# A change to a kernel

A Trainium2 kernel in raw Bass. Each change is traced through the code before it is run; then its result is given, and at the end why.

## The inputs

From the reference program:

~~~python
kernel_name = 'mk_cond_seq_d1_seqx_r4_a2fa7e'
~~~

The reference program's inputs, by name, type and shape:

~~~text
x: float32 [2, 1024, 256]
cond_1024: float32 [2, 256]
mask_BxS_bk0: bool [2, 1024]
L0_cond_qkv_w: float32 [256, 768]
L0_cond_proj_w: float32 [256, 256]
L0_cond_proj_b: float32 [256]
L0_cond_fc1_w: float32 [256, 1024]
L0_cond_fc1_b: float32 [1024]
L0_cond_fc2_w: float32 [1024, 256]
L0_cond_fc2_b: float32 [256]
L0_cond_ada1_w: float32 [256, 256]
L0_cond_ada1_b: float32 [256]
L0_cond_ada2_w: float32 [256, 1536]
L0_cond_ada2_b: float32 [1536]
~~~

## The kernel

This version passes the check below. Parts that the changes do not touch are left out, as marked.

~~~python
from contextlib import ExitStack
import numpy as np
import concourse.bass as bass
from concourse import mybir
F32 = mybir.dt.float32
BF16 = mybir.dt.bfloat16
F32R = mybir.dt.float32r
I32 = mybir.dt.int32
U8 = mybir.dt.uint8
ALU = mybir.AluOpType
ACT = mybir.ActivationFunctionType
AX = mybir.AxisListType
NB, S, C, H = 2, 1024, 256, 16
D = C // H
FF = 4 * C
EPS = 1e-5
P = 128
KC = C // P
HC = P // D
T = NB * S
BLK = 512
KB = 256
NKB = S // KB
KEYS_FAST = KB
KT = KB // P
UNITS = NB * H // 4
QT = S // P
CHUNKS = 8
ROWS = 100
ONE_ROW, MAX_ROW = 96, 97
LEAD_USES = 28
SPLIT_LAG = 5
LAST_STEPS = 11
MASKED = 1.0e30
Q_PARTS = (0, 1, 2, 0, 1, 0)
K_PARTS = (0, 0, 0, 1, 1, 2)
def cond_block(nc, xT, x, cT, mask, mask_cols, ident, wqkv, wp, bp, w1, b1, w2, b2, wa1, ba1, wa2, ba2, out):
    mods_dram = nc.dram_tensor("modulation", (NB, 6 * C), F32, kind="Internal").ap()
    recip_dram = nc.dram_tensor("reciprocals", (4, HC, S), F32, kind="Internal").ap()
    ot_dram = nc.dram_tensor("attention_rows", (UNITS, P, S), F32, kind="Internal").ap()
    with ExitStack() as ctx:
        def sb(name, shape, dt):
            return ctx.enter_context(nc.sbuf_tensor(name, shape, dt))
        def sem(name):
            return ctx.enter_context(nc.semaphore(name))
        def view(region, at, shape, dt=F32):
            size = int(np.prod(shape)) * (1 if dt == F32 else 0.5)
            v = region[:, at:at + int(size)]
            if dt != F32:
                v = v.bitcast(dt)
            names = "abcd"[:len(shape)]
            if len(shape) > 1:
                v = v.rearrange(f"p ({' '.join(names)}) -> p {' '.join(names)}",
                                **{n: s for n, s in zip(names, shape)})
            return v
        r_ots = sb("r_ots", [P, 2 * S], F32)
        ots = view(r_ots, 0, [2, S])
        wa1s = view(r_ots, 0, [KC, C])
        mrow8 = r_ots[0:1, 1024:1536].bitcast(U8).rearrange("p (b s) -> p b s", b=NB)
        ones = r_ots[0:1, 1536:2048].bitcast(BF16)
        r_attn = sb("r_attn", [P, 4608], F32)
        attn = view(r_attn, 0, [4, S])
        wa2s = view(r_attn, 0, [KC, 6 * C])
        ba2s = view(r_attn, 3072, [6 * C])
        wqkvs = sb("wqkvs", [P, KC, 3 * C], F32)
        wps = sb("wps", [P, KC, C], F32)
        w1s = sb("w1s", [P, KC, FF], F32)
        w2s = sb("w2s", [P, FF // P, C], F32)
        cTs = sb("cTs", [P, KC, NB], F32)
        b1s = sb("b1s", [P, FF // P], F32)
        ba1s = sb("ba1s", [P, KC], F32)
# ... lines 72 to 77 left out
        identf = sb("identf", [P, P], F32)
        identb = sb("identb", [P, P], BF16)
        mask8 = sb("mask8", [P, NB * QT], U8)
        maskc = sb("maskc", [P, NB, QT], F32)
        maskb = sb("maskb", [P, NB, KT], F32)
        mbias = sb("mbias", [1, NB, S], BF16)
        flagf = sb("flagf", [1, 1], F32)
        flag = sb("flag", [1, 1], I32)
# ... lines 86 to 91 left out
        PS = ctx.enter_context(nc.psum_tensor("PS", [P, 8, BLK], F32))
# ... lines 93 to 96 left out
        with ExitStack() as first:
            def sb1(name, shape, dt):
                return first.enter_context(nc.sbuf_tensor(name, shape, dt))
# ... lines 100 to 124 left out
        hidl = sb("hidden_low", [P, FF // P, BLK], F32R)
        hid = sb("hidden", [P, 4, BLK], F32)
        fin = [sb("result0", [P, 4, C], F32), fin1]
        w_loaded, x_loaded = sem("w_loaded"), [sem(f"x_loaded{i}") for i in range(4)]
        mask_loaded, mlp_loaded = sem("mask_loaded"), sem("mlp_loaded")
        ada_loaded, ada2_loaded, ba2_loaded = sem("ada_loaded"), sem("ada2_loaded"), sem("ba2_loaded")
        consts = sem("consts")
        rows_dma = sem("rows_dma")
        proj_done, v_done = sem("proj_done"), sem("v_done")
        hi_done = sem("hi_done")
        rest_done, mid_done = sem("rest_done"), sem("mid_done")
        lo_done = sem("lo_done")
        v_evac = sem("v_evac")
        vmask_done = sem("vmask_done")
        q_dma, k_dma = [sem(f"q_dma{i}") for i in range(4)], [sem(f"k_dma{i}") for i in range(2)]
        ada1_done, ada2_done = sem("ada1_done"), sem("ada2_done")
        sil_exp = sem("sil_exp")
# ... lines 142 to 150 left out
        flag_step = sem("flag_step")
# ... lines 152 to 169 left out
        STEPS = UNITS * CHUNKS
        ITEMS = [("q", 0, 0, 0), ("q", 0, 0, 1), ("k", 0), ("k", 1), ("v", 0), ("v", 1), ("q", 0, 1, 0), ("q", 0, 1, 1),
                 ("q", 1, 0, 0), ("q", 1, 0, 1), ("q", 1, 1, 0), ("q", 1, 1, 1)]
        SPLITS = [it for it in ITEMS if it[0] != "v"]
        bank_of = {it: n % 8 for n, it in enumerate(ITEMS)}
        ITEMS_FIRST = 6
        WEIGHTS_AT = 33
        PROJECT_AT = (STEPS - 10, STEPS - 6)
        X1T_BANK = ((6, 6), (6, 7))
        N_Q = len(Q_PARTS) * 16
        G_KDMA = 16 * (KC * len(K_PARTS) + NB)
        def parts_of(item):
            if item[0] == "k":
                return ksp[:, item[1]]
            _, b, c, half = item
            return qsp[:, (2 * b + c) % 3, :, half * BLK:(half + 1) * BLK]
        USES = []
# ... lines 187 to 193 left out
        def uses_before(g):
            if g > STEPS - LAST_STEPS:
                return len(USES)
            return min(LEAD_USES + -(-(2 * QT + 1) * g // CHUNKS), len(USES) - 1)
        def chunk_of(k):
            return k // 4, k % 2, k // 2 % 2
        ORDER = [("item", 8), ("item", 9), ("ada1",), ("item", 10), ("item", 11), ("uses", 2), ("ada2", 0), ("uses", 5),
                 ("ada2", 1), ("uses", 5), ("ada2", 2), ("uses", LEAD_USES - 12)]
        assert sum(o[1] for o in ORDER if o[0] == "uses") == LEAD_USES
        ADA2_BANKS = (7, 0, 1)
        def walk(on_item, on_ada1, on_ada2, on_use):
            used = 0
            for what, *arg in ORDER:
                if what == "item":
                    on_item(arg[0])
                elif what == "ada1":
                    on_ada1()
                elif what == "ada2":
                    on_ada2(arg[0])
                else:
                    for _ in range(arg[0]):
                        on_use(used)
                        used += 1
        RECIP_AT = tuple(uses_before(16 * v + 25) for v in range(2))
        def weights(n):
            if n < 4:
                return [w[:, :, 2 * P * n:2 * P * (n + 1)] for w in (w1s, *w1p)]
            return [w[:, 2 * (n - 4):2 * (n - 3), :] for w in (w2s, *w2p)]
        def nothing(*_):
            pass
        block = ctx.enter_context(nc.Block())
        def sp_wait(signal, value):
            nc.sync.wait_ge(signal, value)
            nc.sync.sem_inc(sp_passed, 1)
        def general_sp(sp, xv, k_rows, load_rows):
            xg = xTs[:, :, 0:NB * KB].rearrange("p k (b t) -> p k b t", b=NB)
            def project(k, kb):
                for b in range(NB):
                    sp.dma_start(xg[:, :, b, :], xv[:, :, b, bass.ds(kb * KB, KB)]).then_inc(g_x, 16)
                sp_wait(g_lo, k + 1)
                for c in range(KC):
                    k_rows(c, g_kdma)
                for b in range(NB):
                    sp.dma_start(kst[ONE_ROW:ONE_ROW + 1, :, b, :],
                                 mbias[0:1, b:b + 1, bass.ds(kb * KB, KB)].to_broadcast([1, H, KB])).then_inc(g_kdma, 16)
                sp_wait(g_kdma, G_KDMA * (k + 1))
# ... lines 240 to 316 left out
        def general_dve(dve, split_maxima):
            def parts_of_k(k):
                dve.wait_ge(g_hi, k + 1)
                nc.vector.tensor_tensor(rest[:, :, :], PS[:, 0:2, :], ksp[:, :, 0, :], ALU.subtract).then_inc(g_rest, 1)
                dve.wait_ge(g_rest, k + 1)
                nc.vector.tensor_copy(ksp[:, :, 1, :], rest[:, :, :]).then_inc(g_mid, 1)
                dve.wait_ge(g_mid, k + 1)
                nc.vector.tensor_tensor(ksp[:, :, 2, :], rest[:, :, :], ksp[:, :, 1, :], ALU.subtract).then_inc(g_lo, 1)
# ... lines 325 to 347 left out
            with dve.Fori(0, NKB) as kb:
                parts_of_k(kb + NKB)
                nc.vector.tensor_copy(maskb[:, :, :], maskc[:, :, bass.ds(kb * KT, KT)]).then_inc(g_vcol, 1)
                dve.wait_ge(g_vcol, kb + 1)
                for b in range(NB):
# ... lines 353 to 360 left out
                with dve.Fori(0, UNITS) as u:
                    for half in range(2):
# ... lines 363 to 365 left out
                        nc.vector.tensor_tensor(ots[:, 1, BLK * half:BLK * (half + 1)], PS[:, 7, :],
                                                ots[:, 0, BLK * half:BLK * (half + 1)], ALU.add).then_inc(g_add, 1)
        def reciprocal_of(dve, v):
            dve.wait_ge(den_dma, 16 * v + 16)
            nc.vector.reciprocal(denom[:, :], denom[:, :]).then_inc(recip_done, 1)
        def split_maxima(eng, ops, src, at, signal, base):
            rs = nmrest[:, at, :]
            ops.tensor_copy(nmsp[:, at, 0, :], src).then_inc(signal, 1)
            eng.wait_ge(signal, base + 1)
            ops.tensor_tensor(rs, src, nmsp[:, at, 0, :], ALU.subtract).then_inc(signal, 1)
            eng.wait_ge(signal, base + 2)
            ops.tensor_copy(nmsp[:, at, 1, :], rs).then_inc(signal, 1)
            eng.wait_ge(signal, base + 3)
            ops.tensor_tensor(rs, rs, nmsp[:, at, 1, :], ALU.subtract).then_inc(signal, 1)
            eng.wait_ge(signal, base + 4)
            ops.tensor_copy(nmsp[:, at, 2, :], rs).then_inc(signal, 1)
        @block.sync
        def _(sp):
            sp.dma_start(wqkvs[:, :, :], wqkv.rearrange("(k p) n -> p k n", p=P)).then_inc(w_loaded, 16)
            xv = xT.rearrange("(k p) t -> p k t", p=P)
            for i in (0, 1, 3, 2):
                sp.dma_start(xTs[:, :, i * BLK:(i + 1) * BLK], xv[:, :, i * BLK:(i + 1) * BLK]).then_inc(x_loaded[i], 16)
            sp.wait_ge(consts, 2)
            for b in range(NB):
                sp.dma_start(kst[ONE_ROW:ONE_ROW + 1, :, b, :],
                             mbias[0:1, b:b + 1, S - KB:S].to_broadcast([1, H, KB])).then_inc(rows_dma, 16)
            sp.dma_start(kst[MAX_ROW:ROWS, :, :, :],
                         ones[0:1, None, :].to_broadcast([1, (ROWS - MAX_ROW) * H * NB * KB // S, S])).then_inc(rows_dma, 16)
            sp.dma_start(qst[ONE_ROW:ONE_ROW + 1, :, :],
                         ones[0:1, None, :].to_broadcast([1, UNITS * 4, S])).then_inc(rows_dma, 16)
            def stack_q(b, c):
                sp.wait_ge(lo_done, SPLITS.index(("q", b, c, 1)) + 1)
                for n, part in enumerate(Q_PARTS):
                    sp.dma_start(qst[D * n:D * (n + 1), H * b + HC * c:H * b + HC * (c + 1), :],
                                 qsp[:, (2 * b + c) % 3, part, :]).then_inc(q_dma[2 * b + c], 16)
            def k_rows(c, signal):
                for n, part in enumerate(K_PARTS):
                    sp.dma_start(kst[D * n:D * (n + 1), HC * c:HC * (c + 1), :, :],
                                 ksp[:, c, part, :].rearrange("p (b t) -> p b t", b=NB)).then_inc(signal, 16)
            def stack_k(c):
                sp.wait_ge(lo_done, SPLITS.index(("k", c)) + 1)
                k_rows(c, k_dma[c])
            stack_q(0, 0)
            stack_k(0)
            stack_q(0, 1)
            stack_k(1)
            sp.dma_start(ba2s[0:NB, :], ba2[None, :].to_broadcast([NB, 6 * C])).then_inc(ba2_loaded, 16)
            stack_q(1, 0)
            stack_q(1, 1)
            def mlp_loads():
                sp.dma_start(wps[:, :, :], wp.rearrange("(k p) n -> p k n", p=P)).then_inc(mlp_loaded, 16)
                sp.dma_start(bps[:, :], bp[None, :].to_broadcast([P, C])).then_inc(mlp_loaded, 16)
                sp.dma_start(w1s[:, :, :], w1.rearrange("(k p) n -> p k n", p=P)).then_inc(mlp_loaded, 16)
                sp.dma_start(b1s[:, :], b1).then_inc(mlp_loaded, 16)
                sp.dma_start(w2s[:, :, :], w2.rearrange("(k p) n -> p k n", p=P)).then_inc(mlp_loaded, 16)
                sp.dma_start(b2s[:, :], b2[None, :].to_broadcast([P, C])).then_inc(mlp_loaded, 16)
            xd = x.rearrange("(t p) c -> p t c", p=P)
            od = out.rearrange("(t p) c -> p t c", p=P)
            def load_x(t):
                sp.dma_start(xb[t % 2][:, :, :], xd[:, 4 * t:4 * t + 4, :]).then_inc(xb_loaded[t % 2], 16)
            def modulation():
                sp.wait_ge(mods_set, 7)
                sp.dma_start(mods_dram, mrows).then_inc(mrows_dma, 16)
                sp.wait_ge(mrows_dma, 16)
                sp.dma_start(mods[:, :, :, :].rearrange("p b m c -> p (b m c)"),
                             mods_dram.rearrange("b n -> (b n)")[None, :].to_broadcast([P, NB * 6 * C])).then_inc(mods_dma, 16)
            def stack_maxima(u):
                sp.wait_ge(red_done, use_of["transpose", u] + 1)
                sp.dma_start(qst[MAX_ROW:ROWS, 4 * u:4 * u + 4, :], nmT[:, u % 2, :]).then_inc(m_dma, 16)
            def rows_out(u):
                sp.wait_ge(ot_evac, 2 * u + 2)
                sp.dma_start(ot_dram[u, :, :], ots[:, u % 2, :]).then_inc(ot_dma[u % 2], 16)
            def load_rows(v, wait=sp.wait_ge):
                rows = ot_dram[bass.ds(2 * v, 2), :, :].rearrange("g (i r) t -> (g i) r t", r=2 * D)
                sp.dma_start(denom[:, :], rows[:, D, :].rearrange("h (s t) -> h s t", t=HC * S // P)).then_inc(den_dma, 16)
                sp.dma_start(numer[:, :], rows[:, 0:D, :]).then_inc(nd_dma, 16)
                wait(recip_done, v + 1)
                back = recip_dram[bass.ds(v, 1), :, :].rearrange("o h t -> (o h) t")
                sp.dma_start(back, denom[:, :]).then_inc(recip_dma, 16)
                wait(recip_dma, 16 * v + 16)
                sp.dma_start(recips[:, :], back[:, None, :].to_broadcast([HC, D, S])).then_inc(nd_dma, 16)
            with nc.sync.register("sp_flag") as r:
                sp.wait_ge(consts, 3)
                sp.reg_load(r, flag[0:1, 0:1])
                with sp.If_eq(r, 0):
                    stack_maxima(0)
# ... lines 452 to 489 left out
            sp.wait_ge(out_dma[1], 48)
        @block.gpsimd
        def _(pool):
            pool.wait_ge(consts, 4)
            for b in range(NB):
                for kt in range(KT):
                    col = maskc[:, b, QT - KT + kt:QT - KT + kt + 1]
                    last = nc.gpsimd.tensor_copy(vaug[:, 4 * b:4 * (b + 1), kt, :, D:2 * D],
                                                 col[:, :, None, None].to_broadcast([P, 4, 4, D]))
            last.then_inc(vmask_done, 1)
            def low_weights(n):
                pool.wait_ge(w_high, n + 1)
                w, high, low = weights(n)
                nc.gpsimd.tensor_tensor(low, w, high, ALU.subtract).then_inc(w_split, 1)
            def low_parts(n):
                pool.wait_ge(mid_done, n + 1)
                parts = parts_of(SPLITS[n])
                nc.gpsimd.tensor_tensor(parts[:, 2, :], rest[:, n % 2, :], parts[:, 1, :], ALU.subtract).then_inc(lo_done, 1)
            def add_bias(n):
                pool.wait_ge(ba2_loaded, 16)
                pool.wait_ge(mods_raw, n + 1)
                m = mrows[:, BLK * n:BLK * (n + 1)]
                nc.gpsimd.tensor_tensor(m, m, ba2s[0:NB, BLK * n:BLK * (n + 1)], ALU.add).then_inc(mods_set, 1)
            def split(u):
                at = u % 2
                pool.wait_ge(red_done, use_of["scores", u, QT - 1, 1] + 1)
                if u >= 2:
                    pool.wait_ge(mx_done, use_of["transpose", u - 2] + 1)
                split_maxima(pool, nc.gpsimd, nmax[:, at, :, :].rearrange("p i t -> p (i t)"), at, nm_split, 5 * u)
# ... lines 519 to 522 left out
            def fold():
                pool.wait_ge(mods_set, 3)
                for h0 in (0, 3):
                    gate = mrow[:, h0 + 2, :]
                    nc.gpsimd.tensor_tensor(mrow[:, h0, :], mrow[:, h0, :], gate, ALU.mult)
                    nc.gpsimd.tensor_tensor(mrow[:, h0 + 1, :], mrow[:, h0 + 1, :], gate, ALU.mult).then_inc(mods_set, 1)
                pool.wait_ge(mods_set, 5)
                for h0 in (0, 3):
                    nc.gpsimd.tensor_tensor(mrow[:, h0 + 1, :], mrow[:, h0 + 1, :], mrow[:, h0 + 2, :], ALU.add).then_inc(mods_set, 1)
            def normalise(v, n):
                pool.wait_ge(nd_dma, 32 * n)
                nc.gpsimd.tensor_tensor(attn[:, bass.ds(v, 1), :].rearrange("p o t -> p (o t)"),
                                        numer[:, :], recips[:, :], ALU.mult).then_inc(attn_ready, 1)
            def shift_x(t):
                if t == 0:
                    pool.wait_ge(mods_dma, 16)
                pool.wait_ge(xb_loaded[t % 2], 16 * (t // 2 + 1))
                nc.gpsimd.tensor_tensor(xb[t % 2][:, :, :], xb[t % 2][:, :, :],
                                        mods[:, t // 2, 0:1, :].to_broadcast([P, 4, C]), ALU.add).then_inc(xb_set, 1)
            def block_x1(t):
                pool.wait_ge(z1_done, t + 1)
                if t >= 2:
                    pool.wait_ge(resid_set, t - 1)
                nc.gpsimd.tensor_tensor(x1[t % 2][:, :, :], y1[:, :, :],
                                        mods[:, t // 2, 1:2, :].to_broadcast([P, 4, C]), ALU.mult).then_inc(x1_scaled, 1)
                pool.wait_ge(xb_set, t + 1)
                pool.wait_ge(x1_scaled, t)
                nc.gpsimd.tensor_tensor(x1[t % 2][:, :, :], x1[t % 2][:, :, :], xb[t % 2][:, :, :],
                                        ALU.add).then_inc(x1_done, 1)
            pool.wait_ge(v_evac, NB * KT)
            with nc.gpsimd.register("pool_flag") as r:
                pool.reg_load(r, flag[0:1, 0:1])
                with pool.If_eq(r, 0):
                    split(1)
# ... lines 557 to 574 left out
                with pool.If_ne(r, 0):
                    fold()
                    with pool.Fori(0, NKB) as kb:
                        with pool.Fori(0, UNITS) as u:
                            pool.wait_ge(g_vm, kb + 1)
                            src = vaug[:, bass.ds(u, 1), :, :, :].rearrange("p o k i d -> p (o k) (i d)")
                            nc.gpsimd.tensor_copy(vunit[:, :, :], src).then_inc(g_vu, 1)
                            pool.wait_ge(g_pv, CHUNKS * UNITS * kb + CHUNKS * u + CHUNKS)
                    with pool.Fori(0, 4) as v:
# ... lines 584 to 589 left out
            def residual(t):
                if t == 0:
                    pool.wait_ge(attn_ready, 4)
                if t >= 2:
                    pool.wait_ge(fin_done, t - 1)
                if t == 0:
                    pool.wait_ge(x1_first, 1)
                else:
                    pool.wait_ge(x1_done, t)
                nc.gpsimd.tensor_tensor(resid[t % 2][:, :, :], x1[t % 2][:, :, :],
                                        mods[:, t // 2, 3:4, :].to_broadcast([P, 4, C]), ALU.add).then_inc(resid_set, 1)
            def finish(t):
                pool.wait_ge(z2_done, t + 1)
                if t >= 2:
                    pool.wait_ge(out_dma[t % 2], 16)
                nc.gpsimd.tensor_tensor(fin[t % 2][:, :, :], y2[:, :, :],
                                        mods[:, t // 2, 4:5, :].to_broadcast([P, 4, C]), ALU.mult).then_inc(fin_scaled, 1)
                pool.wait_ge(fin_scaled, t + 1)
                pool.wait_ge(resid_set, t + 1)
                nc.gpsimd.tensor_tensor(fin[t % 2][:, :, :], fin[t % 2][:, :, :], resid[t % 2][:, :, :],
                                        ALU.add).then_inc(fin_done, 1)
# ... lines 611 to 617 left out
            finish(2)
        @block.tensor
        def _(pe):
            pe.wait_ge(w_loaded, 16)
            keys = xTs[:, :, :].rearrange("p k (b t) -> p k b t", b=NB)[:, :, :, S - KB:S]
            def item(n):
                it = ITEMS[n]
                if n >= 8:
                    pe.wait_ge(rest_done, SPLITS.index(ITEMS[n - 8]) + 1)
                bank = PS[:, n % 8, :]
                for k in range(KC):
                    if it[0] == "q":
                        _, b, c, half = it
                        pe.wait_ge(x_loaded[2 * b + half], 16)
                        last = nc.tensor.matmul(bank, wqkvs[:, k, P * c:P * (c + 1)],
                                                xTs[:, k, b * S + half * BLK:b * S + (half + 1) * BLK],
                                                start=k == 0, stop=k == KC - 1)
                    elif it[0] == "k":
                        c = it[1]
                        pe.wait_ge(x_loaded[1], 16)
                        pe.wait_ge(x_loaded[3], 16)
                        last = nc.tensor.matmul(bank.rearrange("p (b t) -> p b t", b=NB),
                                                wqkvs[:, k, C + P * c:C + P * (c + 1)],
                                                keys[:, k, :, :], start=k == 0, stop=k == KC - 1)
                if it[0] == "v":
                    b = it[1]
                    for kt in range(KT):
                        for k in range(KC):
                            last = nc.tensor.matmul(bank[:, kt * C:(kt + 1) * C], keys[:, k, b, P * kt:P * (kt + 1)],
                                                    wqkvs[:, k, 2 * C:3 * C], start=k == 0, stop=k == KC - 1)
                last.then_inc(v_done if it[0] == "v" else proj_done, 1)
            def ada1():
                pe.wait_ge(ada_loaded, 16 * 3)
                pe.wait_ge(rest_done, SPLITS.index(ITEMS[7]) + 1)
                for m in range(KC):
                    for k in range(KC):
                        last = nc.tensor.matmul(PS[:, 7, NB * m:NB * (m + 1)], wa1s[:, k, P * m:P * (m + 1)],
                                                cTs[:, k, :], start=k == 0, stop=k == KC - 1)
                last.then_inc(ada1_done, 1)
            def ada2(n):
                bank = ADA2_BANKS[n]
                if n == 0:
                    pe.wait_ge(ada2_loaded, 16)
                    pe.wait_ge(dve_step, 4)
                else:
                    pe.wait_ge(rest_done, SPLITS.index(ITEMS[8 + bank]) + 1)
                for k in range(KC):
                    last = nc.tensor.matmul(PS[0:NB, bank, :], sil[:, 2, NB * k:NB * (k + 1)],
                                            wa2s[:, k, BLK * n:BLK * (n + 1)], start=k == 0, stop=k == KC - 1)
                last.then_inc(ada2_done, 1)
            def at_head(ap, h):
                return ap[:, bass.ds(h, 1), :].rearrange("p o t -> p (o t)")
            def scores(bank, b, g, i, tile):
                return nc.tensor.matmul(bank, at_head(qst[0:MAX_ROW, :, P * tile:P * (tile + 1)], 16 * b + 4 * g + i),
                                        at_head(kst[0:MAX_ROW, :, b, :], 4 * g + i), start=True, stop=True)
            def scores_T(slot_, b, g, k):
                half, pr, kt = chunk_of(k)
                for i in range(2 * pr, 2 * pr + 2):
                    last = nc.tensor.matmul(PS[:, 2 * slot_ + i % 2, :],
                                            at_head(kst[0:ROWS, :, b, P * kt:P * (kt + 1)], 4 * g + i),
                                            at_head(qst[0:ROWS, :, BLK * half:BLK * (half + 1)], 16 * b + 4 * g + i),
                                            start=True, stop=True)
                return last
            def with_v(k, v_of):
                half, pr, kt = chunk_of(k)
                for i in range(2):
                    h = 2 * pr + i
                    last = nc.tensor.matmul(PS[32 * h:32 * (h + 1), 7, :], v_of(kt, h),
                                            probs[:, k % 4, i, :], start=kt == 0, stop=kt == KT - 1, tile_position=(0, 32 * h))
                return last
            def use(n):
                what, u, *rest_ = USES[n]
                if n == 0:
                    pe.wait_ge(v_evac, NB * KT)
                    pe.wait_ge(rest_done, SPLITS.index(ITEMS[6]) + 1)
                    pe.wait_ge(rows_dma, 64)
                if n >= 3:
                    pe.wait_ge(red_done, n - 2)
                if what == "transpose":
                    pe.wait_ge(nm_split, 5 * u + 5)
                    if u == 0:
                        pe.wait_ge(consts, 5)
                    last = nc.tensor.transpose(PS[0:96, 4 + n % 3, 0:P // 2].bitcast(BF16),
                                               nmsp[:, u % 2, :, :].rearrange("p s m -> p (s m)"), identb[:, :])
                else:
# ... lines 703 to 737 left out
            def products(g):
                u, k = g // CHUNKS, g % CHUNKS
                pe.wait_ge(exp_done, g + 2)
                if g == 0:
                    pe.wait_ge(vmask_done, 1)
                    pe.wait_ge(mods_raw, 1)
                if g % 4 == 0 and g:
                    pe.wait_ge(ot_evac, g // 4)
                for k_ in (k, k + 1):
                    last = with_v(k_, lambda kt, h: vaug[:, u, kt, h, :])
                last.then_inc(pv_done, 1)
# ... lines 749 to 775 left out
                item(n)
            walk(item, ada1, ada2, use)
            with nc.tensor.register("pe_flag") as r:
                pe.wait_ge(consts, 3)
                pe.reg_load(r, flag[0:1, 0:1])
                with pe.If_eq(r, 0):
                    for g in range(0, STEPS, 2):
# ... lines 783 to 791 left out
            def three_passes(out, a, b, start, stop):
                nc.tensor.matmul(out, a[0], b[0], start=start, stop=False)
                nc.tensor.matmul(out, a[0], b[1], start=False, stop=False)
                return nc.tensor.matmul(out, a[1], b[0], start=False, stop=stop)
            def fc1(t):
                pe.wait_ge(x1Tl_set, 2 * t + 2)
                for f in range(FF // P):
                    n = FF // P * t + f
                    if t == 0:
                        pe.wait_ge(w_split, f // 2 + 1)
                    if n >= 2:
                        pe.wait_ge(gelu_done, n - 1)
                    for c in range(KC):
                        last = three_passes(PS[:, f % 2, :], [w[:, c, P * f:P * (f + 1)] for w in w1p],
                                            (x1Th[:, c, :], x1Tl[:, c, :]), c == 0, c == KC - 1)
                    last.then_inc(fc1_mm, 1)
            def fc2(t):
                for tile in range(4):
                    if tile % 2 == 0 and t >= 1:
                        pe.wait_ge(y2_set, 2 * t - 1 + tile // 2)
                    for f in range(FF // P):
                        if tile == 0:
                            pe.wait_ge(hidl_set, FF // P * t + f + 1)
                        if t == 0 and tile == 0:
                            pe.wait_ge(w_split, 4 + f // 2 + 1)
                        last = three_passes(PS[:, 2 + tile // 2, C * (tile % 2):C * (tile % 2 + 1)],
                                            [h[:, f, P * tile:P * (tile + 1)] for h in (hidh, hidl)],
                                            [w[:, f, :] for w in w2p], f == 0, f == FF // P - 1)
                    if tile % 2:
                        last.then_inc(fc2_mm, 1)
# ... lines 822 to 829 left out
                fc2(t)
        @block.scalar
        def _(act):
            act.dma_start(mrow8[0:1, :, :], mask.rearrange("(o b) s -> o b s", o=1)).then_inc(mask_loaded, 16)
            act.dma_start(mask8[:, :], mask_cols).then_inc(mask_loaded, 16)
            act.dma_start(identf[:, :], ident).then_inc(mask_loaded, 16)
            act.dma_start(cTs[:, :, :], cT.rearrange("(k p) b -> p k b", p=P)).then_inc(ada_loaded, 16)
            act.dma_start(wa1s[:, :, :], wa1.rearrange("(k p) n -> p k n", p=P)).then_inc(ada_loaded, 16)
            act.dma_start(ba1s[:, :], ba1).then_inc(ada_loaded, 16)
            def from_bank(n):
                it = ITEMS[n]
                if it[0] == "v":
                    b = it[1]
                    act.wait_ge(v_done, b + 1)
                    act.wait_ge(consts, 4)
                    for kt in range(KT):
                        nc.scalar.activation(vaug[:, 4 * b:4 * (b + 1), kt, :, 0:D],
                                             PS[:, bank_of[it], C * kt:C * (kt + 1)].rearrange("p (g i d) -> p g i d", i=4, d=D),
                                             ACT.Copy, scale=maskc[:, b, QT - KT + kt:QT - KT + kt + 1]).then_inc(v_evac, 1)
                    return
                act.wait_ge(proj_done, SPLITS.index(it) + 1)
                if it[:3] == ("q", 1, 1):
                    act.wait_ge(q_dma[0], N_Q)
                nc.scalar.copy(parts_of(it)[:, 0, :], PS[:, bank_of[it], :]).then_inc(hi_done, 1)
            def silu_exp():
                act.wait_ge(dve_step, 1)
                nc.scalar.activation(sil[:, 1, :], sil[:, 0, :], ACT.Exp, scale=-1.0).then_inc(sil_exp, 1)
            def ada_out(n):
                act.wait_ge(ada2_done, n + 1)
                nc.scalar.copy(mrows[:, BLK * n:BLK * (n + 1)], PS[0:NB, ADA2_BANKS[n], :]).then_inc(mods_raw, 1)
            from_bank(0)
            act.dma_start(wa2s[:, :, :], wa2.rearrange("(k p) n -> p k n", p=P)).then_inc(ada2_loaded, 16)
            for n in range(1, 8):
                from_bank(n)
            walk(from_bank, silu_exp, ada_out, nothing)
            def exps(slot_, k, signal):
                nc.scalar.activation(probs[:, k % 4, :, :], PS[:, 2 * slot_:2 * slot_ + 2, :], ACT.Exp,
                                     scale=float(D) ** -0.5).then_inc(signal, 1)
            def warm_up():
                nc.scalar.activation(warm[:, :], b1s[:, 0:1], ACT.Gelu)
            def high_weights(n):
                if n == 0:
                    act.wait_ge(mlp_loaded, 16 * 6)
                w, high, _ = weights(n)
                nc.scalar.copy(high, w).then_inc(w_high, 1)
            def rows_out(q):
                u, half = q // 2, q % 2
                act.wait_ge(pv_done, 2 * q + 2)
                if half == 0 and u >= 2:
                    act.wait_ge(ot_dma[u % 2], 16 * (u // 2))
                nc.scalar.copy(ots[:, u % 2, BLK * half:BLK * (half + 1)], PS[:, 7, :]).then_inc(ot_evac, 1)
            def x1T_out(t, c):
                act.wait_ge(x1T_mm, 2 * t + c + 1)
                nc.scalar.copy(x1Th[:, c, :], PS[:, X1T_BANK[min(t, 1)][c], :]).then_inc(x1T_set, 1)
            with nc.scalar.register("act_flag") as r:
                act.wait_ge(consts, 3)
                act.reg_load(r, flag[0:1, 0:1])
                with act.If_eq(r, 0):
                    for g in range(STEPS):
# ... lines 889 to 900 left out
                with act.If_ne(r, 0):
                    def high_parts(k):
                        act.wait_ge(g_proj, k + 1)
                        nc.scalar.copy(ksp[:, :, 0, :], PS[:, 0:2, :]).then_inc(g_hi, 1)
                    with act.Fori(0, NKB) as kb:
                        high_parts(kb)
# ... lines 907 to 933 left out
        def _(dve):
            steps = [0]
            def step(ins):
                steps[0] += 1
                ins.then_inc(dve_step, 1)
                dve.wait_ge(dve_step, steps[0])
            dve.wait_ge(mask_loaded, 48)
            nc.vector.tensor_scalar(mbias[0:1, :, :], mrow8[0:1, :, :], MASKED, -MASKED, ALU.mult, ALU.add).then_inc(consts, 1)
            nc.vector.memset(ones[0:1, :], 1.0).then_inc(consts, 1)
            nc.vector.tensor_reduce(flagf[0:1, :], mrow8[0:1, :, 0:S - KEYS_FAST], AX.XY, ALU.max).then_inc(flag_step, 1)
            dve.wait_ge(flag_step, 1)
            nc.vector.tensor_copy(flag[0:1, :], flagf[0:1, :]).then_inc(consts, 1)
            nc.vector.tensor_copy(maskc[:, :, :], mask8[:, :].rearrange("p (b t) -> p b t", b=NB)).then_inc(consts, 1)
            nc.vector.tensor_copy(identb[:, :], identf[:, :]).then_inc(consts, 1)
            def rest_of(n):
                it = SPLITS[n]
                parts = parts_of(it)
                dve.wait_ge(hi_done, n + 1)
                if n >= 2:
                    dve.wait_ge(lo_done, n - 1)
                nc.vector.tensor_tensor(rest[:, n % 2, :], PS[:, bank_of[it], :], parts[:, 0, :],
                                        ALU.subtract).then_inc(rest_done, 1)
                dve.wait_ge(rest_done, n + 1)
                nc.vector.tensor_copy(parts[:, 1, :], rest[:, n % 2, :]).then_inc(mid_done, 1)
            def silu():
                dve.wait_ge(ada1_done, 1)
                dve.wait_ge(ada_loaded, 16 * 3)
                step(nc.vector.tensor_tensor(sil[:, 0, :].rearrange("p (k b) -> p k b", b=NB),
                                             PS[:, 7, 0:KC * NB].rearrange("p (k b) -> p k b", b=NB),
                                             ba1s[:, :, None].to_broadcast([P, KC, NB]), ALU.add))
                dve.wait_ge(sil_exp, 1)
                step(nc.vector.tensor_scalar_add(sil[:, 1, :], sil[:, 1, :], 1.0))
                step(nc.vector.reciprocal(sil[:, 1, :], sil[:, 1, :]))
                step(nc.vector.tensor_tensor(sil[:, 2, :], sil[:, 0, :], sil[:, 1, :], ALU.mult))
            def read_use(n):
# ... lines 969 to 974 left out
                else:
# ... lines 976 to 978 left out
                    nc.vector.tensor_reduce(nmax[:, u % 2, 2 * pr:2 * pr + 2, qt],
                                            PS[:, 4 + n % 3, :].rearrange("p (i t) -> p i t", i=2),
                                            AX.X, ALU.max, negate=True).then_inc(red_done, 1)
            for n in range(ITEMS_FIRST):
                rest_of(n)
            walk(lambda n: rest_of(SPLITS.index(ITEMS[n])), silu, nothing, read_use)
            def norm(t, half, banks, y, bias, mm, y_set, z_done, used, tiles=range(4)):
                if used and 0 in tiles:
                    dve.wait_ge(*used)
                part = slice(tiles[0], tiles[-1] + 1)
                for i in range(tiles[0] // 2, tiles[-1] // 2 + 1):
                    dve.wait_ge(mm, 2 * t + i + 1)
                    nc.vector.tensor_tensor(y[:, 2 * i:2 * i + 2, :],
                                            PS[:, banks + i, :].rearrange("p (t c) -> p t c", t=2),
                                            bias[:, None, :].to_broadcast([P, 2, C]), ALU.add).then_inc(y_set, 1)
                dve.wait_ge(y_set, 2 * t + tiles[-1] // 2 + 1)
                for i in tiles:
                    ins = nc.vector.bn_stats(stats[:, i, :], y[:, i, :])
                step(ins)
                for i in tiles:
                    ins = nc.vector.bn_aggr(mv[:, half, i, :], stats[:, i, :])
                step(ins)
                var, g, w, a = mv[:, half, part, 1], nwt[:, 0, part], nwt[:, 1, part], nwt[:, 2, part]
                step(nc.vector.tensor_scalar_add(a, var, EPS))
                step(nc.vector.tensor_scalar(w, a, -0.5, None, ALU.mult))
                step(nc.vector.tensor_single_scalar(nwt[:, 3, part].bitcast(I32), a.bitcast(I32), 1, ALU.logical_shift_right))
                step(nc.vector.tensor_scalar(g.bitcast(I32), nwt[:, 3, part].bitcast(I32), -1.0, float(0x5F3759DF), ALU.mult, ALU.add))
                for _ in range(3):
                    step(nc.vector.tensor_tensor(a, g, g, ALU.mult))
                    step(nc.vector.tensor_tensor(a, a, w, ALU.mult))
                    step(nc.vector.scalar_tensor_tensor(g, a, 1.5, g, ALU.add, ALU.mult))
                for i in tiles:
                    ins = nc.vector.tensor_scalar(y[:, i, :], y[:, i, :], mv[:, half, i, 0:1], nwt[:, 0, i:i + 1],
                                                  ALU.subtract, ALU.mult)
                ins.then_inc(z_done, 1)
            def first_x1():
                dve.wait_ge(mods_dma, 16)
                dve.wait_ge(z1_done, 1)
                step(nc.vector.tensor_tensor(x1[0][:, :, :], y1[:, :, :],
                                             mods[:, 0, 1:2, :].to_broadcast([P, 4, C]), ALU.mult))
                dve.wait_ge(xb_set, 1)
                nc.vector.tensor_tensor(x1[0][:, :, :], x1[0][:, :, :], xb[0][:, :, :], ALU.add).then_inc(x1_first, 1)
            def x1T_low(t):
                for c in range(KC):
                    dve.wait_ge(x1T_set, 2 * t + c + 1)
                    nc.vector.tensor_tensor(x1Tl[:, c, :], PS[:, X1T_BANK[min(t, 1)][c], :], x1Th[:, c, :],
                                            ALU.subtract).then_inc(x1Tl_set, 1)
            def hidden_low(t):
                for f in range(FF // P):
                    n = FF // P * t + f
                    dve.wait_ge(gelu_done, n + 1)
                    nc.vector.tensor_tensor(hidl[:, f, :], hid[:, n % 4, :], hidh[:, f, :], ALU.subtract).then_inc(hidl_set, 1)
            def norm1(t):
                if t == 0:
                    dve.wait_ge(mlp_loaded, 16 * 6)
                norm(t, 0, 4, y1, bps, y1_mm, y1_set, z1_done, None if t < 2 else (x1_scaled, t - 1))
            def norm2(t):
                norm(t, 1, 2, y2, b2s, fc2_mm, y2_set, z2_done, (fin_scaled, t) if t else None)
            with nc.vector.register("dve_flag") as r:
                dve.wait_ge(consts, 3)
                dve.reg_load(r, flag[0:1, 0:1])
                before = steps[0]
                with dve.If_eq(r, 0):
# ... lines 1042 to 1081 left out
INPUTS = ("xT", "x", "cT", "mask", "mask_cols", "ident", "wqkv", "wp", "bp", "w1", "b1", "w2", "b2", "wa1", "ba1", "wa2", "ba2")
def kernel(x, cond_1024, mask_BxS_bk0, L0_cond_qkv_w, L0_cond_proj_w, L0_cond_proj_b, L0_cond_fc1_w, L0_cond_fc1_b,
# ... lines 1084 to 1087 left out
    mask = np.asarray(mask_BxS_bk0)
    qkv = np.asarray(L0_cond_qkv_w)
# ... lines 1090 to 1099 left out
    aps = [nc.dram_tensor(f"in_{n}", arrays[n].shape, mybir.dt.from_np(arrays[n].dtype), kind="ExternalInput").ap()
           for n in INPUTS]
    result = nc.dram_tensor("result", (T, C), F32, kind="ExternalOutput").ap()
# ... lines 1103 to 1106 left out
~~~

## The check

Each version is built for the chip and then run in the instruction-level simulator with its race detector on. The run must end, and the outputs must be finite and agree with the reference within bounds. A version can fail by a data race, a semaphore race, a deadlock, NaN or inf, wrong values, a read of memory that it has not written, or a refusal by the build. The simulator fills memory that was never written with NaN and refuses most reads of bytes that still belong to an earlier tile. The race detector takes semaphore waits and drains, with what follows from them, as order. Queue order serves between TensorE's matmuls and transposes, except in the row-tile case below; on another engine it does not order a compute instruction's write after an earlier compute instruction's read, whatever the distance. It also counts as data races, when nothing orders them, two engines on one PSUM bank and 32-partition quadrant, reads included; two matmuls from different row tiles of one tiling mode into one bank and quadrant; and two Pool instructions in which different Q7 cores both read or both write the same 16 partitions, the cores being counted from each operand's start partition. A wait on an engine's compute instruction covers its earlier compute instructions. Most reads of SBUF or PSUM bytes last written under another tensor's name are refused, padding included.

## Change 1, to the kernel above

~~~diff
--- before.py
+++ after.py
@@ -29,6 +29,7 @@
 ROWS = 100
 ONE_ROW, MAX_ROW = 96, 97
 LEAD_USES = 28
+WARM_UP = 9
 SPLIT_LAG = 5
 LAST_STEPS = 11
 MASKED = 1.0e30
@@ -125,9 +126,11 @@
         hidl = sb("hidden_low", [P, FF // P, BLK], F32R)
         hid = sb("hidden", [P, 4, BLK], F32)
         fin = [sb("result0", [P, 4, C], F32), fin1]
-        w_loaded, x_loaded = sem("w_loaded"), [sem(f"x_loaded{i}") for i in range(4)]
+        w_loaded, x_loaded = [sem(f"w_loaded{i}") for i in range(3)], [sem(f"x_loaded{i}") for i in range(4)]
+        mrow_loaded = sem("mrow_loaded")
         mask_loaded, mlp_loaded = sem("mask_loaded"), sem("mlp_loaded")
         ada_loaded, ada2_loaded, ba2_loaded = sem("ada_loaded"), sem("ada2_loaded"), sem("ba2_loaded")
+        zeros_set = sem("zeros_set")
         consts = sem("consts")
         rows_dma = sem("rows_dma")
         proj_done, v_done = sem("proj_done"), sem("v_done")
@@ -135,7 +138,6 @@
         rest_done, mid_done = sem("rest_done"), sem("mid_done")
         lo_done = sem("lo_done")
         v_evac = sem("v_evac")
-        vmask_done = sem("vmask_done")
         q_dma, k_dma = [sem(f"q_dma{i}") for i in range(4)], [sem(f"k_dma{i}") for i in range(2)]
         ada1_done, ada2_done = sem("ada1_done"), sem("ada2_done")
         sil_exp = sem("sil_exp")
@@ -197,8 +199,8 @@
             return min(LEAD_USES + -(-(2 * QT + 1) * g // CHUNKS), len(USES) - 1)
         def chunk_of(k):
             return k // 4, k % 2, k // 2 % 2
-        ORDER = [("item", 8), ("item", 9), ("ada1",), ("item", 10), ("item", 11), ("uses", 2), ("ada2", 0), ("uses", 5),
-                 ("ada2", 1), ("uses", 5), ("ada2", 2), ("uses", LEAD_USES - 12)]
+        ORDER = [("item", 8), ("ada1",), ("item", 9), ("uses", 2), ("item", 10), ("uses", 4), ("item", 11), ("uses", 4),
+                 ("ada2", 0), ("uses", 4), ("ada2", 1), ("uses", 4), ("ada2", 2), ("uses", LEAD_USES - 18)]
         assert sum(o[1] for o in ORDER if o[0] == "uses") == LEAD_USES
         ADA2_BANKS = (7, 0, 1)
         def walk(on_item, on_ada1, on_ada2, on_use):
@@ -381,10 +383,21 @@
             ops.tensor_copy(nmsp[:, at, 2, :], rs).then_inc(signal, 1)
         @block.sync
         def _(sp):
-            sp.dma_start(wqkvs[:, :, :], wqkv.rearrange("(k p) n -> p k n", p=P)).then_inc(w_loaded, 16)
+            wv = wqkv.rearrange("(k p) n -> p k n", p=P)
             xv = xT.rearrange("(k p) t -> p k t", p=P)
-            for i in (0, 1, 3, 2):
+            def load_w(i):
+                sp.dma_start(wqkvs[:, :, C * i:C * (i + 1)], wv[:, :, C * i:C * (i + 1)]).then_inc(w_loaded[i], 16)
+            def load_block(i):
                 sp.dma_start(xTs[:, :, i * BLK:(i + 1) * BLK], xv[:, :, i * BLK:(i + 1) * BLK]).then_inc(x_loaded[i], 16)
+            load_w(0)
+            load_block(0)
+            load_block(1)
+            load_w(1)
+            load_block(3)
+            load_w(2)
+            load_block(2)
+            sp.dma_start(mask8[:, :], mask_cols).then_inc(mask_loaded, 16)
+            sp.dma_start(identf[:, :], ident).then_inc(mask_loaded, 16)
             sp.wait_ge(consts, 2)
             for b in range(NB):
                 sp.dma_start(kst[ONE_ROW:ONE_ROW + 1, :, b, :],
@@ -393,6 +406,9 @@
                          ones[0:1, None, :].to_broadcast([1, (ROWS - MAX_ROW) * H * NB * KB // S, S])).then_inc(rows_dma, 16)
             sp.dma_start(qst[ONE_ROW:ONE_ROW + 1, :, :],
                          ones[0:1, None, :].to_broadcast([1, UNITS * 4, S])).then_inc(rows_dma, 16)
+            sp.dma_start(cTs[:, :, :], cT.rearrange("(k p) b -> p k b", p=P)).then_inc(ada_loaded, 16)
+            sp.dma_start(wa1s[:, :, :], wa1.rearrange("(k p) n -> p k n", p=P)).then_inc(ada_loaded, 16)
+            sp.dma_start(ba1s[:, :], ba1).then_inc(ada_loaded, 16)
             def stack_q(b, c):
                 sp.wait_ge(lo_done, SPLITS.index(("q", b, c, 1)) + 1)
                 for n, part in enumerate(Q_PARTS):
@@ -407,6 +423,7 @@
                 k_rows(c, k_dma[c])
             stack_q(0, 0)
             stack_k(0)
+            sp.dma_start(wa2s[:, :, :], wa2.rearrange("(k p) n -> p k n", p=P)).then_inc(ada2_loaded, 16)
             stack_q(0, 1)
             stack_k(1)
             sp.dma_start(ba2s[0:NB, :], ba2[None, :].to_broadcast([NB, 6 * C])).then_inc(ba2_loaded, 16)
@@ -445,7 +462,7 @@
                 wait(recip_dma, 16 * v + 16)
                 sp.dma_start(recips[:, :], back[:, None, :].to_broadcast([HC, D, S])).then_inc(nd_dma, 16)
             with nc.sync.register("sp_flag") as r:
-                sp.wait_ge(consts, 3)
+                sp.wait_ge(consts, 5)
                 sp.reg_load(r, flag[0:1, 0:1])
                 with sp.If_eq(r, 0):
                     stack_maxima(0)
@@ -490,13 +507,6 @@
             sp.wait_ge(out_dma[1], 48)
         @block.gpsimd
         def _(pool):
-            pool.wait_ge(consts, 4)
-            for b in range(NB):
-                for kt in range(KT):
-                    col = maskc[:, b, QT - KT + kt:QT - KT + kt + 1]
-                    last = nc.gpsimd.tensor_copy(vaug[:, 4 * b:4 * (b + 1), kt, :, D:2 * D],
-                                                 col[:, :, None, None].to_broadcast([P, 4, 4, D]))
-            last.then_inc(vmask_done, 1)
             def low_weights(n):
                 pool.wait_ge(w_high, n + 1)
                 w, high, low = weights(n)
@@ -550,6 +560,7 @@
                 nc.gpsimd.tensor_tensor(x1[t % 2][:, :, :], x1[t % 2][:, :, :], xb[t % 2][:, :, :],
                                         ALU.add).then_inc(x1_done, 1)
             pool.wait_ge(v_evac, NB * KT)
+            pool.wait_ge(consts, 5)
             with nc.gpsimd.register("pool_flag") as r:
                 pool.reg_load(r, flag[0:1, 0:1])
                 with pool.If_eq(r, 0):
@@ -618,10 +629,13 @@
             finish(2)
         @block.tensor
         def _(pe):
-            pe.wait_ge(w_loaded, 16)
             keys = xTs[:, :, :].rearrange("p k (b t) -> p k b t", b=NB)[:, :, :, S - KB:S]
+            pe.wait_ge(zeros_set, 1)
+            for _ in range(WARM_UP):
+                nc.tensor.matmul(PS[:, 7, :], qst[:, 0, 0:P], qst[:, 0, 0:BLK], start=True, stop=True)
             def item(n):
                 it = ITEMS[n]
+                pe.wait_ge(w_loaded["qkv".index(it[0])], 16)
                 if n >= 8:
                     pe.wait_ge(rest_done, SPLITS.index(ITEMS[n - 8]) + 1)
                 bank = PS[:, n % 8, :]
@@ -696,7 +710,7 @@
                 if what == "transpose":
                     pe.wait_ge(nm_split, 5 * u + 5)
                     if u == 0:
-                        pe.wait_ge(consts, 5)
+                        pe.wait_ge(consts, 4)
                     last = nc.tensor.transpose(PS[0:96, 4 + n % 3, 0:P // 2].bitcast(BF16),
                                                nmsp[:, u % 2, :, :].rearrange("p s m -> p (s m)"), identb[:, :])
                 else:
@@ -739,7 +753,7 @@
                 u, k = g // CHUNKS, g % CHUNKS
                 pe.wait_ge(exp_done, g + 2)
                 if g == 0:
-                    pe.wait_ge(vmask_done, 1)
+                    pe.wait_ge(v_evac, NB * KT)
                     pe.wait_ge(mods_raw, 1)
                 if g % 4 == 0 and g:
                     pe.wait_ge(ot_evac, g // 4)
@@ -776,7 +790,7 @@
                 item(n)
             walk(item, ada1, ada2, use)
             with nc.tensor.register("pe_flag") as r:
-                pe.wait_ge(consts, 3)
+                pe.wait_ge(consts, 5)
                 pe.reg_load(r, flag[0:1, 0:1])
                 with pe.If_eq(r, 0):
                     for g in range(0, STEPS, 2):
@@ -830,19 +844,17 @@
                 fc2(t)
         @block.scalar
         def _(act):
-            act.dma_start(mrow8[0:1, :, :], mask.rearrange("(o b) s -> o b s", o=1)).then_inc(mask_loaded, 16)
-            act.dma_start(mask8[:, :], mask_cols).then_inc(mask_loaded, 16)
-            act.dma_start(identf[:, :], ident).then_inc(mask_loaded, 16)
-            act.dma_start(cTs[:, :, :], cT.rearrange("(k p) b -> p k b", p=P)).then_inc(ada_loaded, 16)
-            act.dma_start(wa1s[:, :, :], wa1.rearrange("(k p) n -> p k n", p=P)).then_inc(ada_loaded, 16)
-            act.dma_start(ba1s[:, :], ba1).then_inc(ada_loaded, 16)
+            act.dma_start(mrow8[0:1, :, :], mask.rearrange("(o b) s -> o b s", o=1)).then_inc(mrow_loaded, 16)
             def from_bank(n):
                 it = ITEMS[n]
                 if it[0] == "v":
                     b = it[1]
                     act.wait_ge(v_done, b + 1)
-                    act.wait_ge(consts, 4)
+                    act.wait_ge(consts, 3)
                     for kt in range(KT):
+                        col = maskc[:, b, QT - KT + kt:QT - KT + kt + 1]
+                        nc.scalar.copy(vaug[:, 4 * b:4 * (b + 1), kt, :, D:2 * D],
+                                       col[:, :, None, None].to_broadcast([P, 4, 4, D]))
                         nc.scalar.activation(vaug[:, 4 * b:4 * (b + 1), kt, :, 0:D],
                                              PS[:, bank_of[it], C * kt:C * (kt + 1)].rearrange("p (g i d) -> p g i d", i=4, d=D),
                                              ACT.Copy, scale=maskc[:, b, QT - KT + kt:QT - KT + kt + 1]).then_inc(v_evac, 1)
@@ -858,7 +870,6 @@
                 act.wait_ge(ada2_done, n + 1)
                 nc.scalar.copy(mrows[:, BLK * n:BLK * (n + 1)], PS[0:NB, ADA2_BANKS[n], :]).then_inc(mods_raw, 1)
             from_bank(0)
-            act.dma_start(wa2s[:, :, :], wa2.rearrange("(k p) n -> p k n", p=P)).then_inc(ada2_loaded, 16)
             for n in range(1, 8):
                 from_bank(n)
             walk(from_bank, silu_exp, ada_out, nothing)
@@ -882,7 +893,7 @@
                 act.wait_ge(x1T_mm, 2 * t + c + 1)
                 nc.scalar.copy(x1Th[:, c, :], PS[:, X1T_BANK[min(t, 1)][c], :]).then_inc(x1T_set, 1)
             with nc.scalar.register("act_flag") as r:
-                act.wait_ge(consts, 3)
+                act.wait_ge(consts, 5)
                 act.reg_load(r, flag[0:1, 0:1])
                 with act.If_eq(r, 0):
                     for g in range(STEPS):
@@ -937,14 +948,18 @@
                 steps[0] += 1
                 ins.then_inc(dve_step, 1)
                 dve.wait_ge(dve_step, steps[0])
-            dve.wait_ge(mask_loaded, 48)
+            nc.vector.memset(qst[:, 0, 0:BLK], 0.0).then_inc(zeros_set, 1)
+            nc.vector.memset(ones[0:1, :], 1.0).then_inc(consts, 1)
+            dve.wait_ge(mrow_loaded, 16)
             nc.vector.tensor_scalar(mbias[0:1, :, :], mrow8[0:1, :, :], MASKED, -MASKED, ALU.mult, ALU.add).then_inc(consts, 1)
-            nc.vector.memset(ones[0:1, :], 1.0).then_inc(consts, 1)
-            nc.vector.tensor_reduce(flagf[0:1, :], mrow8[0:1, :, 0:S - KEYS_FAST], AX.XY, ALU.max).then_inc(flag_step, 1)
-            dve.wait_ge(flag_step, 1)
-            nc.vector.tensor_copy(flag[0:1, :], flagf[0:1, :]).then_inc(consts, 1)
-            nc.vector.tensor_copy(maskc[:, :, :], mask8[:, :].rearrange("p (b t) -> p b t", b=NB)).then_inc(consts, 1)
-            nc.vector.tensor_copy(identb[:, :], identf[:, :]).then_inc(consts, 1)
+            def masks():
+                dve.wait_ge(mask_loaded, 32)
+                nc.vector.tensor_copy(maskc[:, :, :], mask8[:, :].rearrange("p (b t) -> p b t", b=NB)).then_inc(consts, 1)
+                nc.vector.tensor_copy(identb[:, :], identf[:, :]).then_inc(consts, 1)
+            def set_flag():
+                nc.vector.tensor_reduce(flagf[0:1, :], mrow8[0:1, :, 0:S - KEYS_FAST], AX.XY, ALU.max).then_inc(flag_step, 1)
+                dve.wait_ge(flag_step, 1)
+                nc.vector.tensor_copy(flag[0:1, :], flagf[0:1, :]).then_inc(consts, 1)
             def rest_of(n):
                 it = SPLITS[n]
                 parts = parts_of(it)
@@ -981,6 +996,10 @@
                                             AX.X, ALU.max, negate=True).then_inc(red_done, 1)
             for n in range(ITEMS_FIRST):
                 rest_of(n)
+                if n == 1:
+                    masks()
+                if n == 3:
+                    set_flag()
             walk(lambda n: rest_of(SPLITS.index(ITEMS[n])), silu, nothing, read_use)
             def norm(t, half, banks, y, bias, mm, y_set, z_done, used, tiles=range(4)):
                 if used and 0 in tiles:
@@ -1035,7 +1054,7 @@
             def norm2(t):
                 norm(t, 1, 2, y2, b2s, fc2_mm, y2_set, z2_done, (fin_scaled, t) if t else None)
             with nc.vector.register("dve_flag") as r:
-                dve.wait_ge(consts, 3)
+                dve.wait_ge(consts, 5)
                 dve.reg_load(r, flag[0:1, 0:1])
                 before = steps[0]
                 with dve.If_eq(r, 0):
~~~

### Trace

1. Hunks in order.
- `WARM_UP = 9` is added.
- `w_loaded` becomes a list of three. `mrow_loaded` and `zeros_set` are new, and `vmask_done` goes.
- `ORDER` interleaves uses, items, `ada1` and `ada2` differently.
- SP: the `wqkvs` load is split in three. `mask8`, `identf`, `cTs`, `wa1s`, `ba1s` and `wa2s` move to SP.
- Flag waits go from `consts` 3 to 5 on SP, PE, ACT and DVE. Pool gains a wait of 5.
- Pool loses the `vaug` mask columns, and ACT gains them in `from_bank`.
- PE: nine warm-up matmuls read `qst[:, 0, ...]` into bank 7. `item` waits on its own weight slice. The transpose waits `consts` 4, and `products` waits `v_evac`.
- DVE: a memset of `qst[:, 0, 0:BLK]` is added, the constants are reordered, and `masks()` and `set_flag()` run between `rest_of` calls.

2. Numbering of `consts`. All five increments come from DVE, in this order: `ones` memset 1, `mbias` 2, `maskc` 3, `identb` 4, `flag` 5. SP needs `ones` and `mbias` and waits 2. `from_bank` reads `maskc` and waits 3. The transpose reads `identb` and waits 4. Register loads read `flag` and wait 5. Each number names the right producer.

3. Split weights. `wqkvs[:, :, C * i:C * (i + 1)]` with i = 0, 1, 2 gives columns 0–255, 256–511 and 512–767. `"qkv".index(it[0])` gives 0, 1, 2. A q item reads P*c to P*(c+1), at most 256. A k item reads C + P*c upwards, and a v item reads 2C to 3C. Each has its own semaphore and waits for the full 16. `keys` needs blocks 1 and 3, and the k items that precede v on PE wait for both. Closed.

4. `mask_loaded` receives two DMAs of 16, and DVE waits 32, which is the full total. `ada_loaded` receives three and the waits stay at 48. `ada2_loaded` receives one. No partial count is used. `mrow8` has its own semaphore and is waited for before `mbias`.

5. Does moving `wa1s` break `r_ots`? `wa1s` takes columns 0–511, `mrow8` 1024–1535 and `ones` 1536–2047. They are disjoint. ACT's later copies into `ots[:, 1, :]` cover `mrow8` and `ones`. ACT now waits `consts` 5, so the flag reduction is over, and the first use on PE waits `rows_dma` 64, before the products those copies depend on. Closed.

6. Mask columns on ACT. `nc.scalar.copy(vaug[..., D:2 * D], ...)` writes columns 16–31 and the activation writes 0–15, so the two do not overlap. The source is SBUF `maskc`, legal for ScalarE. `v_evac` sits on the later activation, and a wait on it covers the earlier copy. `products` waits `v_evac` at 4, as does Pool. Closed.

7. Can the new order deadlock? DVE runs `rest_of(0)` and `rest_of(1)`, which need `hi_done` 1 and 2 from items 0 and 1, then `masks()`, whose DMAs stand on SP before any wait. So `consts` reaches 3 before ACT needs it at item 4. `set_flag()` waits only on DVE's own reduction. In `walk`, PE does item 8, `ada1`, item 9, then two uses. ACT does bank 8, `silu_exp`, bank 9. DVE does the rest of 8, `silu`, the rest of 9. `silu` needs `sil_exp`, which needs `dve_step` 1, set by `silu`'s first step. `ada1` needs `ada_loaded`, issued by SP after `consts` 2. No cycle is printed. The bodies of `use` and `read_use` and Pool's calls of `low_parts` and `split` are partly left out.

8. `ada2(0)` uses bank 7 after `dve_step` 4, so the `silu` read of bank 7 is over. `ada2(1)` and `ada2(2)` use banks 0 and 1 and wait for `rest_done` of items 8 and 9. Uses rotate through banks 4 to 6. Use counts: 2+4+4+4+4+10 = 28, equal to `LEAD_USES`. Closed.

9. Warm-up matmuls. They write `PS[:, 7, :]`, 512 fp32 columns, one bank. The next writer of bank 7 is item 7, also on PE, and its readers wait `proj_done`. The memset of `qst` precedes them through `zeros_set`, so no unwritten byte is read in the range. There is no bank conflict.

10. Who writes the bytes of `qst` that the warm-up reads? The operands are `qst[:, 0, 0:P]` and `qst[:, 0, 0:BLK]`: every partition of `qst`, head 0, columns 0–511. The declaration is left out, but `scores_T` reads `qst[0:ROWS, ...]` with ROWS = 100, so partition 96 is included. Three printed groups of DMAs write head 0.
 - `stack_q(0, 0)` writes rows 0–95 after `lo_done`. That follows `mid_done`, `rest_done`, `hi_done` and `proj_done`, whose matmul comes after the warm-up on PE. Ordered.
 - `stack_maxima(0)` writes rows 97–99 after `red_done`, likewise after PE work. Ordered.
 - `sp.dma_start(qst[ONE_ROW:ONE_ROW + 1, :, :], ...)` writes row 96, all 32 heads, columns 0–1023.

11. What orders that third DMA after the warm-up reads? SP's only preceding wait is `sp.wait_ge(consts, 2)`. The printed SP code from its start to this DMA contains no other. `consts` 2 comes from DVE's `mbias` instruction, after `wait_ge(mrow_loaded, 16)`. DVE has waited on nothing from PE by then: its sequence is memset `qst`, memset `ones`, wait for the mask row, `mbias`. So `consts` 2 orders the memset before the DMA, which settles write after write, but not the PE reads.

12. Could PE's reads be ordered another way? PE waits `zeros_set` 1 and then issues nine matmuls with no increment on any. The first PE signal is `proj_done` at item 1 or item 0's last matmul, and SP first depends on it in `stack_q`, which comes after the row-96 DMA. So the read of partition 96, head 0, columns 0–511 and the DMA write of the same bytes have no path between them in the write-after-read direction. `pe.wait_ge(rows_dma, 64)` orders only the later uses. Warm-up results are overwritten, so the values would not suffer, but the accesses are unordered: the Trainium skill's architecture page says engines run in parallel and synchronise only through semaphores.

13. Remaining places. `wa2s` on SP after `stack_k(0)` lands in `r_attn`, whose visible other users come after `ada2`. `cTs` and `ba1s` have sole writers. Nothing else printed is unordered.

14. Weighing. The one fault found is the unordered pair of the warm-up read of `qst` row 96 and SP's `ones` DMA into that row. It holds on every schedule as a missing order and occurs near the start. Deadlock, unwritten reads and wrong values found no support. The forecast is a data race reported on `qst`.

Verdict before the run: it fails with a data race (chance of passing: 6 in 100).

### Result

The version failed with a data race.

~~~text
RaceCondition: Single-core race (core 0)
WRITE(r_qst) without proper synchronization with prior op READ(r_qst) which is PE instruction #9, but this WRITE is only synchronized with PE instructions through #0. The current op is SDMA packets on HWDGE queue of SP (qSPDynamicHW) engines 0,1,2,3,4,5,6,7,8,9,10,11,12,13,14,15 (#12 on engine 0).
Prior Instruction I-755 :  PE Matmult out=[dt.float32@PS_set+3584:[[4096, 128], [1, 512]]] in=[dt.bfloat16@r_qst_set:[[32768, 128], [1, 512]], dt.bfloat16@r_qst_set:[[32768, 128], [1, 128]]] start_tensor_calc=True stop_tensor_calc=True tile_size=(128, 128) tile_position=(0, 0) 
Current Instruction I-65 :  SP DMACopy out=[dt.bfloat16@r_qst_set+3145728:[[32768, 1], [1024, 32], [1, 1024]]] in=[dt.bfloat16@r_ots_set+3072:[[4096, 1], [0, 32], [1, 1024]]] queue=qSPDynamicHW mode=Copy oob_is_err=True cce_op=AluOpType.bypass single_packet=False ant_dge_precooked=False  update:S[rows_dma]+=16
~~~

## Trying a fix

Steps 10 to 12 found it: READ is PE instruction #9, the last warm-up matmul, and WRITE is SP's row-96 DMA I-65, ordered with PE only through #0. The DMA needs a wait on later PE work; `proj_done` 1 supplies it and leaves the warm-up intact.

~~~diff
--- before.py
+++ after.py
@@ -405,4 +405,5 @@
             sp.dma_start(kst[MAX_ROW:ROWS, :, :, :],
                          ones[0:1, None, :].to_broadcast([1, (ROWS - MAX_ROW) * H * NB * KB // S, S])).then_inc(rows_dma, 16)
+            sp.wait_ge(proj_done, 1)
             sp.dma_start(qst[ONE_ROW:ONE_ROW + 1, :, :],
                          ones[0:1, None, :].to_broadcast([1, UNITS * 4, S])).then_inc(rows_dma, 16)
~~~

The first `proj_done` increment sits on item 0's last matmul, behind all nine warm-ups on PE, so the wait covers their reads. Item 0 needs only `zeros_set`, `w_loaded[0]` and `x_loaded[0]`; SP issues both loads earlier, so no cycle arises. `rows_dma` still totals 64. The remaining risk is a second fault in a left-out line, such as a region shared by the moved loads, that the first race hid. Chance of passing: 87 in 100.

The patched version passed the check.

The run confirms that `sp.wait_ge(proj_done, 1)` orders the row-96 DMA after the warm-up reads and closes no cycle; the patched version was not run on a chip. It cures the fault. The cost is extra order: that DMA, and the loads of `cTs`, `wa1s` and `ba1s` behind it on SP, now wait for item 0 and so for its two loads. `stack_q(0, 0)` and what follows it already did, through `lo_done`. An increment on the last warm-up matmul, with SP waiting on it, would order less.

## Why change 1 failed

The rule comes from the check: semaphore waits and drains, with what follows from them, count as order. The architecture page of the Trainium skill agrees that engines run in parallel and meet only through semaphores.

Before change 1 the same DMA stood, but the first printed PE read of `qst` followed `pe.wait_ge(rows_dma, 64)`.

On a chip the race is real but likely harmless: the operands are finite zeros or ones, and item 7 overwrites bank 7 with `start=k == 0`. Not run.

The trace in hindsight. Steps 10 to 12 decided it, and they hold.

Step 13 is false in "whose visible other users come after `ada2`": the `ba2s` load also writes `r_attn`, follows `stack_k(1)` on SP, and has no wait on `ada2`. It is safe by place: `wa2s` takes columns 0–3071 and `ba2s` starts at 3072.

Step 7 rested partly on the left-out `use` and `read_use`. The patched version keeps the new order of items and uses, so its run settles the deadlock doubt for the simulator. No second fault was named.

To carry over. When an added warm-up reads a borrowed buffer, list every later write into the bytes that it reads, and find for each what orders it after the read. If the writer waits only on the instruction that filled the buffer, it is ordered after that fill, not after the read.
